# A change to a kernel

A Trainium2 kernel in raw Bass for eight cores. Each change is traced through the code before it is run; then its result is given, and at the end why.

## The inputs

From the reference program:

~~~python
kernel_name = 'mk_seq_preln_d1_jaxref_1024_e7882f'
def setup_inputs(seed: int = 0):
    np.random.seed(seed)
    _w = jnp.asarray
    def _L0_attn_setup():
        import jax, jax.numpy as jnp
        import numpy as np
        import math
        EMBED_DIM = 1024
        NUM_HEADS = 16
        NUM_KV_HEADS = 16
        DEPTH = 12
        HEAD_DIM = EMBED_DIM // NUM_HEADS // 2
        LAMBDA_INIT = 0.8 - 0.6 * math.exp(-0.3 * DEPTH)
        EPS = 1e-05
        THETA = 0.0001
        def rope(q):
            b, s, h, d = q.shape
            pos = jnp.arange(s, dtype=jnp.float32)[:, None]
            freq = 1.0 / THETA ** (2.0 * jnp.arange(d // 2, dtype=jnp.float32) / d)
            ang = pos * freq
            cos = jnp.cos(ang)[None, :, None, :].astype(q.dtype)
            sin = jnp.sin(ang)[None, :, None, :].astype(q.dtype)
            qr = q.reshape(b, s, h, d // 2, 2)
            q0, q1 = (qr[..., 0], qr[..., 1])
            out = jnp.stack([q0 * cos - q1 * sin, q0 * sin + q1 * cos], axis=-1)
            return out.reshape(q.shape)
        key = jax.random.key(seed)
        ks = jax.random.split(key, 10)
        d = EMBED_DIM
        sd = 1.0 / math.sqrt(d)
        return {'x': jax.random.normal(ks[0], (1, 2048, d), dtype=jnp.float32), 'Wq': jax.random.normal(ks[1], (d, d), dtype=jnp.float32) * sd, 'Wk': jax.random.normal(ks[2], (d, d), dtype=jnp.float32) * sd, 'Wv': jax.random.normal(ks[3], (d, d), dtype=jnp.float32) * sd, 'Wo': jax.random.normal(ks[4], (d, d), dtype=jnp.float32) * sd, 'lambda_q1': jax.random.normal(ks[5], (HEAD_DIM,), dtype=jnp.float32) * 0.1, 'lambda_k1': jax.random.normal(ks[6], (HEAD_DIM,), dtype=jnp.float32) * 0.1, 'lambda_q2': jax.random.normal(ks[7], (HEAD_DIM,), dtype=jnp.float32) * 0.1, 'lambda_k2': jax.random.normal(ks[8], (HEAD_DIM,), dtype=jnp.float32) * 0.1, 'subln_g': jnp.ones((2 * HEAD_DIM,), dtype=jnp.float32)}
    _L0_attn_in = _L0_attn_setup()
    def _L0_ffn_setup():
        import jax, jax.numpy as jnp
        import numpy as np
        B, S, D, E = (4, 4096, 1024, 8)
        key = jax.random.key(seed)
        ks = jax.random.split(key, 6)
        scale = 1.0 / np.sqrt(D)
        return {'tokens': jax.random.normal(ks[0], (B, S, D), dtype=jnp.float32), 'gate_w': jax.random.normal(ks[1], (D, E), dtype=jnp.float32) * scale, 'w0': jax.random.normal(ks[2], (D, D), dtype=jnp.float32) * scale, 'b0': jax.random.normal(ks[3], (D,), dtype=jnp.float32) * 0.01, 'w1': jax.random.normal(ks[4], (D, D), dtype=jnp.float32) * scale, 'b1': jax.random.normal(ks[5], (D,), dtype=jnp.float32) * 0.01}
    _L0_ffn_in = _L0_ffn_setup()
    _d = {
        "L0_attn_x": _L0_attn_in["x"],
        "L0_attn_Wq": _L0_attn_in["Wq"],
        "L0_attn_Wk": _L0_attn_in["Wk"],
        "L0_attn_Wv": _L0_attn_in["Wv"],
        "L0_attn_Wo": _L0_attn_in["Wo"],
        "L0_attn_lambda_q1": _L0_attn_in["lambda_q1"],
        "L0_attn_lambda_k1": _L0_attn_in["lambda_k1"],
        "L0_attn_lambda_q2": _L0_attn_in["lambda_q2"],
        "L0_attn_lambda_k2": _L0_attn_in["lambda_k2"],
        "L0_attn_subln_g": _L0_attn_in["subln_g"],
        "L0_ffn_gate_w": _L0_ffn_in["gate_w"],
        "L0_ffn_w0": _L0_ffn_in["w0"],
        "L0_ffn_b0": _L0_ffn_in["b0"],
        "L0_ffn_w1": _L0_ffn_in["w1"],
        "L0_ffn_b1": _L0_ffn_in["b1"],
    }
    _x0 = _d["L0_attn_x"]
    _d["L0_attn_x"] = jax.random.normal(jax.random.fold_in(jax.random.key(seed), 1), (4, 4096, 1024), dtype=_x0.dtype)
    del _x0
    return _d
~~~

## The kernel

This version passes the check below. Parts that the changes do not touch are left out, as marked.

~~~python
import numpy as np
import ml_dtypes
import concourse.bass as bass
import concourse.mybir as mybir
from concourse.bass_utils import run_bass_kernel_spmd
from contextlib import ExitStack
F32 = mybir.dt.float32
BF16 = mybir.dt.bfloat16
I32 = mybir.dt.int32
AF = mybir.ActivationFunctionType
ALU = mybir.AluOpType
AX = mybir.AxisListType
B, S, D = 4, 4096, 1024
QT = 2048
NT = 32
NCH = 8
LAMBDA_INIT = 0.8 - 0.6 * float(np.exp(-3.6))
EPS = 1e-5
SCALE = float(1.0 / np.sqrt(32.0))
NU = 32
US = 2 * NT
NTL = NU * US
RING = 12
GROUP = 4
XB = 8
# ... lines 26 to 32 stand in the diff
        self.n = 0
    def up(self, by=1):
        self.n += by
        return self.n
def unit_order():
    order = [(p, qc) for p in range(4) for qc in range(3)]
    order += [(p, qc) for qc in range(2) for p in (4, 5)]
    order += [(p, qc) for qc in range(2) for p in (6, 7)]
# ... lines 41 to 80 left out
def burst_of(u, ls):
    slot, r = ls // 8, ls % 8
    places = (3, 4, 7) if slot == 3 and norm_of(u) else BURSTS
    return (slot, places.index(r)) if u < NU and r in places else (None, None)
def tail_slot(u, k):
    for c in range(3):
        if 0 <= 8 * u + k - TAIL_AT[c] < 34:
            return c, 8 * u + k - TAIL_AT[c]
    return None, None
# ... lines 90 to 102 left out
def part_of(u, ls):
    slot, b = burst_of(u, ls)
# ... lines 105 to 116 left out
def value_order():
    values, sums, k, g = [], [], 0, 0
    for i in range(NTL + US):
        u, ls = i // US, i % US
# ... lines 121 to 145 left out
def use_numbers():
    use, rot = {}, {}
    def add(label):
# ... lines 149 to 169 left out
        for ls in range(US):
# ... lines 171 to 179 left out
USE, ROT, FIRST_MAIN, FIRST_END = use_numbers()
VALUES, SUMS = value_order()
def stored_all(kind, q, b):
    return 32 * sum(1 for k, r in ROT.items() if k[:2] == (kind, q) and r % 2 == b)
def square_set(q, ev):
    if q == 0:
        return ((0, None), (0, ("n", 0, 0)), (1, None))[ev]
    return ((0, ("n", 0, 1) if q == 1 else ("n", q - 1, 2)),
            (1, ("n", 0, 2) if q == 1 else ("n", q - 1, 1)),
            (0, ("n", q, 0)))[ev]
def build_program():
    nc = bass.Bass("TRN2", target_bir_lowering=False)
    def din(name, shape, dt=F32):
        return nc.dram_tensor(name, shape, dt, kind="ExternalInput").ap()
    def dint(name, shape, dt=BF16):
        return nc.dram_tensor(name, shape, dt, kind="Internal").ap()
# ... lines 196 to 205 left out
    gvec_d = din("gvec", [128, 1])
    lamv_d = din("lamv", [1, 128])
# ... lines 208 to 210 left out
    identf_d = din("identf", [128, 128])
    ones32_d = din("ones32", [128, 32], BF16)
    blk8_d = din("blk8", [128, 32], BF16)
    out_d = nc.dram_tensor("out", [QT, D], F32, kind="ExternalOutput").ap()
    K_s = dint("K_s", [4, 2, 128, S])
    Q_s = dint("Q_s", [4, 2, 128, QT])
    V_s = dint("V_s", [8, 128, NT * 128])
# ... lines 218 to 220 left out
    def sem(name):
        return st.enter_context(nc.semaphore(name))
# ... lines 223 to 226 left out
    s_cst = sem("s_cst")
# ... lines 228 to 230 left out
    s_wk = sem("s_wk")
    s_wq = sem("s_wq")
    s_wv = sem("s_wv")
# ... lines 234 to 238 left out
    s_h = sem("s_h")
    s_tr = sem("s_tr")
    s_ht = sem("s_ht")
    s_pu = sem("s_pu")
    s_pe = sem("s_pe")
    s_re = sem("s_re")
    s_rt = sem("s_rt")
    s_sqt = sem("s_sqt")
    s_sqv = sem("s_sqv")
    s_kst = [[sem(f"s_kst{q}_{b}") for b in range(2)] for q in range(4)]
    s_qst = [[sem(f"s_qst{q}_{b}") for b in range(2)] for q in range(4)]
    s_vst = [[sem(f"s_vst{q}_{b}") for b in range(2)] for q in range(4)]
    s_mp = sem("s_mp")
    s_ml = sem("s_ml")
    s_ms = sem("s_ms")
    s_mr = sem("s_mr")
    s_mst = sem("s_mst")
    s_kz = sem("s_kz")
# ... lines 257 to 262 stand in the diff
    s_zb = sem("s_zb")
    s_xy = sem("s_xy")
    s_zf = sem("s_zf")
    s_cu = sem("s_cu")
    s_cl = sem("s_cl")
    s_cr = sem("s_cr")
    s_can = sem("s_can")
# ... lines 270 to 289 left out
    identb = sb(st, "identb_s", [128, 128], BF16)
    identf = sb(st, "identf_s", [128, 128], F32)
    ones32 = sb(st, "ones32_s", [128, 32], BF16)
    blk8 = sb(st, "blk8_s", [128, 32], BF16)
    ones8 = sb(st, "ones8", [8, 512], BF16)
    gvec = sb(st, "gvec_s", [128, 1], F32)
    gg = sb(st, "gg_s", [128, 1], F32)
    lamv = sb(st, "lamv_s", [128, 128], F32)
# ... lines 298 to 300 left out
    mx = sb(st, "mx", [32, 16], F32)
# ... lines 302 to 304 left out
    rst = sb(st, "rst", [128, 16], F32)
    rsp = sb(st, "rsp", [128, 32], F32)
    Kb = [sb(st, f"Kb{i}", [128, S], BF16) for i in range(3)]
# ... lines 308 to 310 left out
    Vb = [sb(st, f"Vb{i}", [128, NT * 128], BF16) for i in range(2)]
    Qb = [[sb(st, f"Qb{i}_{m}", [128, 512], BF16) for m in range(2)] for i in range(3)]
    xs = sb(st, "xs", [128, 512], F32)
    asum = sb(st, "asum", [128, 512], F32)
    zt = sb(st, "zt", [128, 512], F32)
# ... lines 316 to 318 left out
    zm = sb(st, "zm", [128, 16], F32)
    zl = sb(st, "zl", [128, 16], F32)
    zi = sb(st, "zi", [128, 16], F32)
    zrep = zt
    hbs = ExitStack()
    hb = [sb(hbs, f"hb{i}", [128, D], BF16) for i in range(2)]
# ... lines 325 to 342 left out
    tec = sb(p1, "tec", [128, 512], F32)
    tes = sb(p1, "tes", [128, 512], F32)
    tos = sb(p1, "tos", [128, 512], F32)
    toc = sb(p1, "toc", [128, 512], F32)
    Est = [sb(p1, f"Est{i}", [128, 512], BF16) for i in range(2)]
    Ost = [sb(p1, f"Ost{i}", [128, 512], BF16) for i in range(2)]
    sqe = sb(p1, "sqe", [128, 512], BF16)
    sqo = sb(p1, "sqo", [128, 512], BF16)
    sqA = [sb(p1, f"sqA{i}", [128, 512], BF16) for i in range(4)]
    sqB = [sb(p1, f"sqB{i}", [128, 512], BF16) for i in range(4)]
# ... lines 353 to 377 left out
    trb = [ps(pro, f"trb{i}", [128, 1024], BF16) for i in range(2)]
# ... lines 379 to 398 left out
    def taken_before(label):
# ... lines 400 to 405 left out
        return USE[LAST_OUT[2 + n] if n < 6 else LAST[n - 6]] + 1
# ... lines 407 to 410 left out
    def sync_program(sp):
        def load_tile(t):
            if t >= XB:
                sp.wait_ge(s_h, t - XB + 1)
            sp.dma_start(out=xb[t % XB][:, :], in_=x_d[t * 128:(t + 1) * 128, :]
                         ).then_inc(s_xld[t % XB], 16)
        load_tile(0)
# ... lines 418 to 429 stand in the diff
                    sp.dma_start(out=dst[:, i * 1024:(i + 1) * 1024],
                                 in_=src[:, i * 1024:(i + 1) * 1024]).then_inc(s_tab[i], 16)
        def load_keys(u, m):
# ... lines 433 to 440 stand in the diff
            if ks >= 3:
                sp.wait_ge(s_smm, key_end(ks - 3))
            for hd in range(2):
                m8 = 4 * (p % 2) + 2 * hd + m
                for e in range(2):
                    r = 64 * hd + 16 * e
                    sp.dma_start(out=Kb[b][r:r + 16, :], in_=K_s[q, e, m8 * 16:m8 * 16 + 16, :]
                                 ).then_inc(s_kld[b], 16)
        def load_values(u):
            vs, p = value_seq(u), unit(u)[0]
            for i in range(2):
                sp.wait_ge(s_vst[p // 2][i], 128)
            if vs >= 2:
                sp.wait_ge(s_satt, value_end(vs - 2))
            sp.dma_start(out=Vb[vs % 2][:, :], in_=V_s[p, :, :]).then_inc(s_vld[vs % 2], 16)
        def load_queries(u):
            p, qc = unit(u)
            q, b = p // 2, u % 3
            for i in range(2):
                if stored_all("q", q, i) > 0:
                    sp.wait_ge(s_qst[q][i], stored_all("q", q, i))
            if u >= 3:
                sp.wait_ge(s_smm, US * (u - 2))
            for m in range(2):
                for hd in range(2):
                    m8 = 4 * (p % 2) + 2 * hd + m
                    for e in range(2):
                        r = 64 * hd + 16 * e
                        sp.dma_start(out=Qb[b][m][r:r + 16, :],
                                     in_=Q_s[q, e, m8 * 16:m8 * 16 + 16, qc * 512:qc * 512 + 512]
                                     ).then_inc(s_qld[b], 16)
        def load_shifts(u):
            p = unit(u)[0]
            q, b = p // 2, u % 3
            sp.wait_ge(s_mst, 16 * (q + 1))
            for m in range(2):
                for hd in range(2):
                    m8 = 4 * (p % 2) + 2 * hd + m
                    sp.dma_start(out=Qb[b][m][64 * hd + 32:64 * hd + 33, :],
                                 in_=M_s[q, m8:m8 + 1, :]).then_inc(s_qld[b], 16)
        def load_chunk(c):
            n = NCH if c < 3 else NCH - 1
            for b in range(2):
                sp.wait_ge(s_ast[c][b], chunk_stored(c, b, NU - 1 if c < 3 else NU - 2))
            if c == 0:
                sp.wait_ge(s_w2, 16)
            else:
                sp.wait_ge(s_pu, USE[("wo", c - 1, 3, 1)] + 1)
            sp.dma_start(out=attT.rearrange("p (g t) -> p g t", g=NCH)[:, 0:n, :],
                         in_=attn_v[:, 0:n, c * 512:(c + 1) * 512]).then_inc(s_atl, 16)
            for t in range(4):
                if c >= 1:
# ... lines 493 to 499 stand in the diff
            load_queries(u)
            if new:
                load_values(u)
            load_shifts(u)
            if new:
                load_keys(u, 1)
            if u in CHUNK_AT:
                load_chunk(CHUNK_AT[u])
        load_chunk(3)
        for t in range(4):
            for h in range(2):
                sp.wait_ge(s_y, 28 + 2 * t + h + 1)
                sp.dma_start(out=out_d[3 * 512 + t * 128:3 * 512 + t * 128 + 128, h * 512:h * 512 + 512],
                             in_=zb[t][:, h * 512:h * 512 + 512]).then_inc(s_fin[t], 16)
        for t in range(4):
            sp.wait_ge(s_out[t], 48)
            sp.wait_ge(s_fin[t], 32)
    def tensor_program(te):
        te.wait_ge(s_idb, 16)
        def open_use(label):
            if taken_before(label) > 0:
                te.wait_ge(s_pe, taken_before(label))
            return bank_of(label)
        def project(label, lo, hi):
            kind, q = label[0], label[1]
# ... lines 525 to 527 left out
            if kind == "v":
                for n in range(2 * lo, 2 * hi):
                    tl, cc = n // NCH, n % NCH
                    tok = cc * S + (2 * label[2] + tl) * 128
                    mm = te.matmul(bank.rearrange("p (r t c) -> p r t c", r=2, t=2)[:, :, tl, :],
# ... lines 533 to 535 left out
            else:
                c, e = label[2], label[3]
                w = wk if kind == "k" else wq
                for cc in range(lo, hi):
                    mm = te.matmul(bank[:, :], w[:, cc * 256 + e * 128:cc * 256 + e * 128 + 128],
                                   hT[:, cc * S + c * 512:cc * S + c * 512 + 512],
                                   start=(cc == 0), stop=(cc == NCH - 1), skip_group_check=True)
            if hi == NCH:
                mm.then_inc(s_pu, 1)
        def norms(q, ev):
            bank = open_use(("n", q, ev))
            sq = (sqA, sqB)[square_set(q, ev)[0]]
            c0 = 4 if ev == 1 else 0
            te.wait_ge(s_sqv, ROT[("q", q, 3) if ev == 2 else ("k", q, c0 + 3)] + 1)
            for j in range(4):
                mm = te.matmul(bank[32 * j:32 * j + 32, :], blk8[:, :], sq[j][:, :],
# ... lines 552 to 566 stand in the diff
            if part == 0:
# ... lines 568 to 573 stand in the diff
            elif part >= 2:
                project(("v", 0, 2 * c + part - 2), 0, NCH)
            if c == 4 and part == 1:
                te.wait_ge(s_cst, 80)
                norms(0, 0)
                norms(0, 2)
        norms(0, 1)
        te.wait_ge(s_pe, FIRST_MAIN)
        def score_tile(i):
            u, m, j = i // US, i // NT % 2, i % NT
            p = i % 2
# ... lines 585 to 591 stand in the diff
                r = 64 * hd
                for kh in range(2):
                    k0 = j * 128 + kh * 64
                    mm = te.matmul(psS[kh * 64:kh * 64 + 64, p * 1024 + hd * 512:p * 1024 + hd * 512 + 512],
                                   Kb[ks % 3][r:r + 64, k0:k0 + 64], Qb[u % 3][m][r:r + 64, :],
                                   start=True, stop=True, tile_position=(r, kh * 64))
            mm.then_inc(s_smm, 1)
        def value_tile(k):
            n, j = k // NT, k % NT
            vs, p0 = value_seq(n // 2), k % RING * 1024
            if j == 0:
# ... lines 603 to 608 stand in the diff
                for hd in range(2):
                    mm = te.matmul(bank[hd * 64:hd * 64 + 64, :],
                                   Vb[vs % 2][r:r + 64, j * 128 + hd * 64:j * 128 + hd * 64 + 64],
                                   pt[r:r + 64, p0 + hd * 512:p0 + hd * 512 + 512],
                                   start=(j == 0), stop=(j == NT - 1), tile_position=(r, hd * 64),
                                   skip_group_check=True)
            mm.then_inc(s_satt, 1)
        def sum_tiles(g):
            k = GROUP * g
            n, j = k // NT, k % NT
# ... lines 619 to 621 left out
            for q in range(GROUP):
                p0 = (k + q) % RING * 1024
                for hd in range(2):
                    c0 = 64 * (q % 2) + 32 * hd
                    mm = te.matmul(psZ[c0:c0 + 32, :], ones32[:, :],
# ... lines 627 to 629 left out
            mm.then_inc(s_zb, 1)
        def out_proj(label, lo, hi):
# ... lines 632 to 636 left out
            for cc in range(lo, hi):
                mm = te.matmul(bank[:, :], attT[:, cc * 512 + t * 128:cc * 512 + t * 128 + 128],
# ... lines 639 to 642 left out
        def turn_h2(label, lo, hi):
# ... lines 644 to 647 left out
            for j in range(lo // 2, hi // 2):
                f = (4 * a + j) * 128
                mm = te.transpose(bank[:, j * 128:j * 128 + 128], h2[t % 2][:, f:f + 128], identf[:, :])
            if hi == NCH:
                mm.then_inc(s_pu, 1)
        def gate(label, lo, hi):
# ... lines 654 to 659 left out
            for cc in range(lo, hi):
                mm = te.matmul(bank[:, 0:8], h2f[t % 2][:, cc * 128:cc * 128 + 128],
# ... lines 662 to 665 left out
        def expert(label, lo, hi):
# ... lines 667 to 670 left out
            for cc in range(lo, hi):
                mm = te.matmul(bank[:, :], h2T[t][:, cc * 128:cc * 128 + 128],
# ... lines 673 to 676 left out
        def side(label, lo, hi):
            kind = label[0]
# ... lines 679 to 688 left out
        for i in range(NTL + US):
            u, ls = i // US, i % US
# ... lines 691 to 701 left out
        def last_proj(t, h, lo, hi):
            bank = bank_of(("wo", 3, t, h))
            for cc in range(lo, hi):
                mm = te.matmul(bank[:, :], attT[:, cc * 512 + t * 128:cc * 512 + t * 128 + 128],
# ... lines 706 to 708 left out
        def turn_last(t):
            te.wait_ge(s_h2, 12 + t + 1)
            for a, bank in ((0, psX), (1, psY)):
# ... lines 712 to 715 left out
                for j in range(4):
                    f = (4 * a + j) * 128
                    mm = te.transpose(bank[:, j * 128:j * 128 + 128], h2[t % 2][:, f:f + 128],
# ... lines 719 to 741 left out
    def vector_program(ve):
        dv = Count()
        def step(inst):
            inst.then_inc(s_dv, 1)
            ve.wait_ge(s_dv, dv.up())
        def inverse_root(y, x, a):
            step(ve.tensor_scalar(y.bitcast(I32), x.bitcast(I32), -0.5, ROOT_BITS, op0=ALU.mult,
                                  op1=ALU.add))
            for _ in range(3):
                step(ve.scalar_tensor_tensor(a, y, -0.5, y, op0=ALU.mult, op1=ALU.mult))
                step(ve.tensor_tensor(a, a, x, op=ALU.mult))
                step(ve.scalar_tensor_tensor(y, a, 1.5, y, op0=ALU.add, op1=ALU.mult))
# ... lines 754 to 780 left out
        def rotate(label):
            kind, q, c, e = label
# ... lines 783 to 793 left out
            else:
                ve.tensor_tensor(tos[:, :], bank[:, :], sn, op=ALU.mult)
                ve.tensor_tensor(toc[:, :], bank[:, :], cs, op=ALU.mult).then_inc(s_pe, 1)
        def keep_values(label):
            _, q, vt = label
            ve.wait_ge(s_pu, USE[label] + 1)
            if vt >= 2:
                ve.wait_ge(s_vst[q][vt % 2], 16 * (vt // 2))
            elif q >= 1:
                ve.wait_ge(s_vst[q - 1][vt % 2], 128)
            ve.tensor_copy(vst[vt % 2][:, :], bank_of(label)[:, :]).then_inc(s_pe, 1)
        def largest(q, ev):
            label = ("n", q, ev)
            ve.wait_ge(s_pu, USE[label] + 1)
            ve.reduce_max(red[:, :], bank_of(label)[:, :], axis=AX.X).then_inc(s_pe, 1)
            ve.wait_ge(s_pe, USE[label] + 1)
            for j in range(4):
                i = ve.tensor_copy(mx[:, 4 * ev + j:4 * ev + j + 1], red[32 * j:32 * j + 32, :])
            step(i)
        def shift_product():
            ve.reduce_max(mx[:, 12:13], mx[:, 0:8], axis=AX.X)
            step(ve.reduce_max(mx[:, 13:14], mx[:, 8:12], axis=AX.X))
            ve.tensor_tensor(mx[:, 14:15], mx[:, 12:13], mx[:, 13:14], op=ALU.mult).then_inc(s_mp, 1)
        def shift_row(q):
            ve.wait_ge(s_ms, q + 1)
            if q >= 1:
# ... lines 820 to 836 stand in the diff
                continue
# ... lines 838 to 853 stand in the diff
                ve.wait_ge(s_can, n // 2)
            ve.wait_ge(s_zb, (n + 1) * NT // GROUP)
            ve.transpose(zt[:, :], psZ[:, :]).then_inc(s_zf, 1)
            ve.wait_ge(s_zf, n + 1)
        def take_values(n):
            ve.wait_ge(s_satt, (n + 1) * NT)
            step(ve.tensor_copy(xs[:, :], psX[:, :]))
            ve.tensor_tensor(asum[:, :], xs[:, :], psY[:, :], op=ALU.add).then_inc(s_xy, 1)
        def invert():
            zt3 = zt.rearrange("p (b r) -> p b r", r=32)
            step(ve.tensor_tensor(zr[0:64, :], zt3[0:64, :, 0], zt3[64:128, :, 0], op=ALU.add))
            step(ve.reciprocal(zr[0:64, :], zr[0:64, :]))
# ... lines 866 to 872 left out
        def first_map(u):
            ve.wait_ge(s_xy, 2 * u + 1)
            step(ve.tensor_tensor(t1[u % 2][:, :], asum[:, :], zrep[:, :], op=ALU.mult))
        def second_map(u):
            ve.wait_ge(s_xy, 2 * u + 2)
            step(ve.tensor_tensor(xs[:, :], asum[:, :], zrep[:, :], op=ALU.mult))
            step(ve.scalar_tensor_tensor(t1[u % 2][:, :], xs[:, :], lamneg[:, 0:1], t1[u % 2][:, :],
                                         op0=ALU.mult, op1=ALU.add))
        def turn_squares(u):
            step(ve.tensor_tensor(xs[:, :], t1[u % 2][:, :], t1[u % 2][:, :], op=ALU.mult))
            step(ve.transpose(zt[:, :], xs[:, :]))
        def mean_square(u):
            step(ve.reduce_sum(zp[:, :], zt.rearrange("p (b r) -> p b r", r=32)[:, :, :], axis=AX.X))
            for g in range(4):
                h0 = 64 * (g // 2)
# ... lines 888 to 900 stand in the diff
                ve.wait_ge(s_ast[qc][u % 2], chunk_stored(qc, u % 2, u - 2))
            dst = anbuf[u % 2][:, :]
            if u == NU - 1:
                ve.wait_ge(s_pu, USE[("wo", 2, 3, 1)] + 1)
                dst = attT[:, (NCH - 1) * 512:NCH * 512]
            ve.scalar_tensor_tensor(dst, t1[u % 2][:, :], gg[:, 0:1], zrep[:, :],
                                    op0=ALU.mult, op1=ALU.mult).then_inc(s_can, 1)
        def add_residual(label):
            _, c, t, h = label
            ve.wait_ge(s_pu, USE[label] + 1)
            ve.wait_ge(s_x1l[t], 16 * (c + 1))
            ve.tensor_tensor(x1[t][:, h * 512:h * 512 + 512], bank_of(label)[:, :],
                             x1[t][:, h * 512:h * 512 + 512], op=ALU.add).then_inc(s_pe, 1)
        def keep_turned(label):
            _, c, t, a = label
            ve.wait_ge(s_pu, USE[label] + 1)
            if 4 * c + t >= 2:
                ve.wait_ge(s_h2t, 2 * (4 * c + t - 2) + a + 1)
            ve.tensor_copy(h2f[t % 2][:, a * 512:a * 512 + 512], bank_of(label)[:, :]
                           ).then_inc(s_pe, 1)
        def keep_logits(label):
            _, c, t = label
            ve.wait_ge(s_pu, USE[label] + 1)
            ve.tensor_copy(lg[:, 8 * t:8 * t + 8], bank_of(label)[:, 0:8]).then_inc(s_pe, 1)
        def keep_expert(label):
# ... lines 926 to 931 left out
            ve.tensor_tensor(zb[t][:, h * 512:h * 512 + 512], bank_of(label)[:, :],
                             bbc[e][:, h * 512:h * 512 + 512], op=ALU.add).then_inc(s_pe, 1)
        def take(label):
            kind = label[0]
# ... lines 936 to 941 left out
            elif kind == "t":
                keep_turned(label)
            elif kind == "g":
                keep_logits(label)
            else:
                keep_expert(label)
        def stats2(c, t):
            ve.wait_ge(s_pe, USE[("wo", c, t, 1)] + 1)
            ve.bn_stats(bst[:, 0:6], x1[t][:, 0:512])
            step(ve.bn_stats(bst[:, 6:12], x1[t][:, 512:1024]))
            step(ve.bn_aggr(mv[:, 2 * t:2 * t + 2], bst[:, 0:12]))
# ... lines 953 to 959 stand in the diff
                ve.wait_ge(s_pu, USE[("t", ct[0], ct[1], 1)] + 1)
            ve.tensor_scalar(h2[t % 2][:, :], x1[t][:, :], mv[:, 2 * t:2 * t + 1], rst[:, 4 + t:5 + t],
                             op0=ALU.subtract, op1=ALU.mult).then_inc(s_h2, 1)
        def first_choice(c):
            lg3 = lg.rearrange("p (t e) -> p t e", e=8)
            ve.wait_ge(s_pe, USE[("g", c, 3)] + 1)
            step(ve.reduce_max(gs[:, 0:4], lg3, axis=AX.X))
            m1 = gs[:, 0:4].unsqueeze(2).to_broadcast([128, 4, 8])
            ve.tensor_tensor(lgd.rearrange("p (t e) -> p t e", e=8)[:, :, :], lg3, m1,
                             op=ALU.subtract).then_inc(s_g1, 1)
            ve.tensor_tensor(gs[:, 4:8], lg3[:, :, 0], gs[:, 0:4], op=ALU.is_equal)
            step(ve.tensor_tensor(lgm.rearrange("p (t e) -> p t e", e=8)[:, :, :], lg3, m1,
# ... lines 972 to 992 left out
        def add_expert(c, e, t):
            dst = (x1[t], zb[t])[e]
# ... lines 995 to 1016 left out
        for i in range(NTL + US):
            u, ls = i // US, i % US
            if ls == 1 and u >= 1:
                take_sums(2 * u - 1)
            if ls == 33 and u < NU:
                take_sums(2 * u)
            if ls == 3 and u >= 1:
                take_values(2 * u - 1)
            if ls == 35 and u < NU:
                take_values(2 * u)
            label, lo, hi = part_of(u, ls)
# ... lines 1028 to 1033 stand in the diff
                invert()
                spread(zq)
            if ls == 8 and u >= 1:
                second_map(u - 1)
# ... lines 1038 to 1044 stand in the diff
            if u < NU and ls == NORM_STEP and norm_of(u):
                largest(norm_of(u)[0], norm_of(u)[1])
                if norm_of(u)[1] == 2:
                    shift_product()
            if ls == 28 and u >= 1:
                finish_unit(u - 1)
            if ls == 31 and u < NU and norm_of(u) and norm_of(u)[1] == 2:
                shift_row(norm_of(u)[0])
        def stats_last(t):
            ve.wait_ge(s_pe, USE[("wo", 3, t, 1)] + 1)
            ve.bn_stats(bst[:, 0:6], x1[t][:, 0:512])
            step(ve.bn_stats(bst[:, 6:12], x1[t][:, 512:1024]))
# ... lines 1057 to 1059 left out
        def add_half(t, h):
# ... lines 1061 to 1064 left out
            ve.scalar_tensor_tensor(zb[t][:, f], zb[t][:, f], gs[:, 36 + t:37 + t], x1[t][:, f],
                                    op0=ALU.mult, op1=ALU.add).then_inc(s_y, 1)
# ... lines 1067 to 1089 left out
    def scalar_program(sc):
        def lambda_exps():
            sc.wait_ge(s_lam, 1)
            sc.activation(lamr[:, 2:3], lamr[:, 0:1], AF.Exp)
            sc.activation(lamr[:, 3:4], lamr[:, 1:2], AF.Exp).then_inc(s_lam, 1)
        def rstd(t):
            a = t % XB
            sc.wait_ge(s_var, t + 1)
            sc.activation(rsp[:, 24 + a:25 + a], rsp[:, a:a + 1], AF.Ln).then_inc(s_lnl, 1)
# ... lines 1099 to 1101 left out
        def normalize(t):
            a, b = t % XB, t % 2
            sc.wait_ge(s_nmr, t + 1)
            if t >= 2:
                sc.wait_ge(s_tr, t - 1)
            sc.activation(hb[b][:, :], xb[a][:, :], AF.Identity, bias=rsp[:, 16 + a:17 + a],
                          scale=rsp[:, 8 + a:9 + a]).then_inc(s_h, 1)
        def keep_turned(t):
            sc.wait_ge(s_tr, t + 1)
            sc.copy(hT_v[:, :, t * 128:(t + 1) * 128],
                    trb[t % 2].rearrange("p (c f) -> p c f", c=NCH)[:, :, :]).then_inc(s_ht, 1)
# ... lines 1113 to 1124 stand in the diff
            sc.wait_ge(s_mp, q + 1)
# ... lines 1126 to 1137 stand in the diff
            sc.wait_ge(s_g2, c + 1)
            sc.activation(gs[:, 40:44], gs[:, 16:20], AF.Exp).then_inc(s_ge, 1)
        def tanh_half(c, e, t):
            sc.wait_ge(s_pe, USE[("e", c, e, t, 1)] + 1)
            if c == 3:
                sc.wait_ge(s_h2t, 32)
            elif e == 0 and t < 2:
                sc.wait_ge(s_pu, USE[("t", c, t + 2, 1)] + 1)
            else:
                sc.wait_ge(s_y, 8 * c + 4 * e + t - 1)
            sc.activation(tanh_of(c, e, t)[:, :], zb[t][:, :], AF.Tanh, scale=0.5).then_inc(s_sil, 1)
# ... lines 1149 to 1156 left out
        sc.wait_ge(s_pe, FIRST_MAIN)
        for i in range(NTL + US):
            u, ls = i // US, i % US
            p, r = i % 2, i % RING
            if i < NTL:
                sc.wait_ge(s_smm, i + 1)
                if i >= RING and (i - RING) % GROUP == 0:
                    sc.wait_ge(s_zb, (i - RING) // GROUP + 1)
# ... lines 1165 to 1170 stand in the diff
            if b == 1 and tail_slot(u, slot)[0] is not None:
                between(*tail_slot(u, slot))
        def normalize_last(t):
            sc.wait_ge(s_v2, t + 1)
            sc.activation(rst[:, 8 + t:9 + t], rst[:, t:t + 1], AF.Ln).then_inc(s_l2, 1)
            sc.activation(mv[:, 8 + t:9 + t], mv[:, 2 * t:2 * t + 1], AF.Identity, scale=-1.0
                          ).then_inc(s_nm, 1)
            sc.wait_ge(s_l2, t + 1)
            sc.activation(rst[:, 4 + t:5 + t], rst[:, 8 + t:9 + t], AF.Exp, scale=-0.5
# ... lines 1180 to 1182 left out
            sc.activation(rst[:, 12 + t:13 + t], mv[:, 8 + t:9 + t], AF.Identity,
                          scale=rst[:, 4 + t:5 + t]).then_inc(s_nm, 1)
# ... lines 1185 to 1189 left out
            sc.activation(h2[t % 2][:, :], x1[t][:, :], AF.Identity, bias=rst[:, 12 + t:13 + t],
                          scale=rst[:, 4 + t:5 + t]).then_inc(s_h2, 1)
# ... lines 1192 to 1212 left out
    def gpsimd_program(gp):
        def load_weight(kind, q):
            dst, src, done = {"k": (wk, wk_d, s_wk), "q": (wq, wq_d, s_wq), "v": (wv, wv_d, s_wv)}[kind]
            if q >= 1:
                last = {"k": ("k", q - 1, 7, 1), "q": ("q", q - 1, 3, 1), "v": ("v", q - 1, 15)}
                gp.wait_ge(s_pu, USE[last[kind]] + 1)
            gp.dma_start(out=dst.rearrange("p (c f) -> p c f", c=NCH)[:, :, :],
                         in_=src.rearrange("(c p) f -> p c f", p=128)[:, :, q * 256:q * 256 + 256]
                         ).then_inc(done, 16)
        for kind in "kqv":
            load_weight(kind, 0)
        for b in range(3):
            gp.memset(Kb[b][:, :], 1.0)
            for m in range(2):
                i = gp.memset(Qb[b][m][:, :], 0.0)
        i.then_inc(s_kz, 1)
        stored = [None, None]
        def rotate(kind, q, c):
# ... lines 1231 to 1241 stand in the diff
            for e, src in ((0, Est[b]), (1, Ost[b])):
                gp.dma_start(out=dram[q, e, :, c * 512:c * 512 + 512], in_=src[:, :]
# ... lines 1244 to 1249 stand in the diff
            sq = (sqA, sqB)[square_set(q, ev)[0]][c % 4]
            gp.tensor_tensor(sqe[:, :], Est[b][:, :], Est[b][:, :], op=ALU.mult)
            gp.tensor_tensor(sqo[:, :], Ost[b][:, :], Ost[b][:, :], op=ALU.mult).then_inc(s_sqt, 1)
            gp.wait_ge(s_sqt, r + 1)
            gp.tensor_tensor(sq[:, :], sqe[:, :], sqo[:, :], op=ALU.add).then_inc(s_sqv, 1)
            gp.wait_ge(s_sqv, r + 1)
        def store_values(q, vt):
            b = vt % 2
            gp.wait_ge(s_pe, USE[("v", q, vt)] + 1)
            gp.dma_start(out=V_s.rearrange("r p f -> p r f")[:, 2 * q:2 * q + 2, vt * 256:vt * 256 + 256],
                         in_=vst[b].rearrange("p (r f) -> p r f", r=2)[:, :, :]
                         ).then_inc(s_vst[q][b], 16)
        def store_row(q):
# ... lines 1263 to 1275 stand in the diff
            gp.wait_ge(s_can, u + 1)
            gp.dma_start(out=attn_s[p * 128:(p + 1) * 128, qc * 512:qc * 512 + 512],
                         in_=anbuf[u % 2][:, :]).then_inc(s_ast[qc][u % 2], 16)
        def load_last_weights():
            gp.wait_ge(s_pe, USE[("v", 3, 15)] + 1)
            for i in range(2):
                gp.wait_ge(s_vst[3][i], 128)
                gp.wait_ge(s_kst[3][i], 128)
                gp.wait_ge(s_qst[3][i], 64)
            gp.wait_ge(s_mst, 64)
            for dst, src in ((wo, wo_d), (wT[0], w0_d), (wT[1], w1_d)):
                gp.dma_start(out=dst.rearrange("p (c f) -> p c f", c=NCH)[:, :, :],
                             in_=src.rearrange("(c p) f -> p c f", p=128)).then_inc(s_w2, 16)
            for dst, src in ((bbc[0], b0_d), (bbc[1], b1_d)):
                gp.dma_start(out=dst[:, :], in_=src[0:1, :].partition_broadcast(128)).then_inc(s_w2, 16)
            gp.dma_start(out=gwf.rearrange("p (c e) -> p c e", c=NCH)[:, :, :],
                         in_=gw_d.rearrange("(c p) e -> p c e", p=128)).then_inc(s_w2, 16)
        def cast_turned(c, t, a):
            if c < 3:
                gp.wait_ge(s_pe, USE[("t", c, t, a)] + 1)
            else:
                gp.wait_ge(s_te, 2 * t + a + 1)
            if c >= 1 and a == 0:
                gp.wait_ge(s_pu, USE[("e", c - 1, 1, t, 1)] + 1)
# ... lines 1300 to 1358 left out
def kernel(L0_attn_x, L0_attn_Wq, L0_attn_Wk, L0_attn_Wv, L0_attn_Wo,
# ... lines 1360 to 1364 left out
    lamv = np.concatenate([f32(L0_attn_lambda_q1), f32(L0_attn_lambda_k1),
# ... lines 1366 to 1368 left out
    shared = {
# ... lines 1370 to 1373 left out
        "gvec": np.tile(f32(L0_attn_subln_g), 2).reshape(128, 1), "lamv": lamv,
        "identb": ident.astype(ml_dtypes.bfloat16), "identf": ident,
        "ones32": np.ones((128, 32), dtype=np.float32).astype(ml_dtypes.bfloat16),
        "blk8": np.tile(np.kron(np.eye(8, dtype=np.float32), np.ones((16, 1), dtype=np.float32)),
# ... lines 1378 to 1398 left out
~~~

## The check

Each version is built for the chip and then run in the instruction-level simulator with its race detector on. The run must end, and the outputs must be finite and agree with the reference within bounds. A version can fail by a data race, a semaphore race, a deadlock, NaN or inf, wrong values, a read of memory that it has not written, or a refusal by the build. The simulator fills memory that was never written with NaN and refuses most reads of bytes that still belong to an earlier tile.

## Change 1, to the kernel above

~~~diff
--- before.py
+++ after.py
@@ -26,7 +26,10 @@
 BURSTS = (2, 4, 7)
 CUTS = (0, 3, 6, NCH)
 NORM_STEP = 25
-ROOT_STEP = 20
+EARLY = (4, 8)
+ROOT_STEPS = (22, 25)
+ROOT_STEP = 24
+NEWTON_FROM = 15
 ROOT_BITS = float(0x5F3759DF)
 class Count:
     def __init__(self):
@@ -257,6 +260,9 @@
     s_kld = [sem(f"s_kld{i}") for i in range(3)]
     s_qld = [sem(f"s_qld{i}") for i in range(3)]
     s_vld = [sem(f"s_vld{i}") for i in range(2)]
+    s_q0 = sem("s_q0")
+    s_kl = sem("s_kl")
+    s_vl = sem("s_vl")
     s_smm = sem("s_smm")
     s_se = sem("s_se")
     s_satt = sem("s_satt")
@@ -418,12 +424,16 @@
         sp.dma_start(out=identb[:, :], in_=identb_d[:, :]).then_inc(s_idb, 16)
         for t in range(1, 4):
             load_tile(t)
-        for dst, src in ((identf, identf_d), (ones32, ones32_d),
-                         (blk8, blk8_d), (gvec, gvec_d)):
-            sp.dma_start(out=dst[:, :], in_=src[:, :]).then_inc(s_cst, 16)
-        sp.dma_start(out=lamv[:, :], in_=lamv_d[0:1, :].partition_broadcast(128)).then_inc(s_cst, 16)
         for t in range(4, NT):
+            if t in (4, 5, 7):
+                sp.wait_ge({4: s_wk, 5: s_wq, 7: s_wv}[t], 16)
             load_tile(t)
+            if t == 9:
+                for dst, src in ((identf, identf_d), (ones32, ones32_d),
+                                 (blk8, blk8_d), (gvec, gvec_d)):
+                    sp.dma_start(out=dst[:, :], in_=src[:, :]).then_inc(s_cst, 16)
+                sp.dma_start(out=lamv[:, :], in_=lamv_d[0:1, :].partition_broadcast(128)
+                             ).then_inc(s_cst, 16)
             if t % 4 == 0 and t < 20:
                 i = t // 4 - 1
                 for dst, src in ((cosT, cos_d), (sinT, sin_d)):
@@ -433,8 +443,6 @@
             ks = key_seq(u, m)
             p = unit(u)[0]
             q, b = p // 2, ks % 3
-            if ks == 0:
-                sp.wait_ge(s_kz, 1)
             for i in range(2):
                 if stored_all("k", q, i) > 0:
                     sp.wait_ge(s_kst[q][i], stored_all("k", q, i))
@@ -493,7 +501,26 @@
                     sp.wait_ge(s_y, 8 * (c - 1) + 4 + t + 1)
                 r = c * 512 + t * 128
                 sp.dma_start(out=x1[t][:, :], in_=x_d[r:r + 128, :]).then_inc(s_x1l[t], 16)
-        for u in range(NU):
+        def load_first():
+            load_queries(0)
+            sp.wait_ge(s_kz, 1)
+            early = 7 * 512
+            for f, n in ((slice(0, early), 1), (slice(early, S), 0)):
+                for i in range(2):
+                    sp.wait_ge(s_kst[0][i], stored_all("k", 0, i) - 32 * n * (i == ROT[("k", 0, 7)] % 2))
+                for hd in range(2):
+                    for e in range(2):
+                        r = 64 * hd + 16 * e
+                        sp.dma_start(out=Kb[0][r:r + 16, f],
+                                     in_=K_s[0, e, 32 * hd:32 * hd + 16, f]
+                                     ).then_inc((s_kl, s_kld[0])[n], 16)
+                for i in range(2):
+                    sp.wait_ge(s_vst[0][i], 128 - 16 * n)
+                sp.dma_start(out=Vb[0][:, f], in_=V_s[0, :, f]
+                             ).then_inc((s_vl, s_vld[0])[n], 16)
+            load_keys(0, 1)
+        load_first()
+        for u in range(1, NU):
             new = FRESH[u]
             if new:
                 load_keys(u, 0)
@@ -552,15 +579,17 @@
                                start=True, stop=True, tile_position=(0, 32 * j),
                                skip_group_check=True)
             mm.then_inc(s_pu, 1)
+        def turn_tile(t):
+            te.wait_ge(s_h, t + 1)
+            if t >= 2:
+                te.wait_ge(s_ht, t - 1)
+            for c in range(NCH):
+                mm = te.transpose(trb[t % 2][:, c * 128:(c + 1) * 128],
+                                  hb[t % 2][:, c * 128:(c + 1) * 128], identb[:, :])
+            mm.then_inc(s_tr, 1)
         for t in range(NT + 4):
-            if t < NT:
-                te.wait_ge(s_h, t + 1)
-                if t >= 2:
-                    te.wait_ge(s_ht, t - 1)
-                for c in range(NCH):
-                    mm = te.transpose(trb[t % 2][:, c * 128:(c + 1) * 128],
-                                      hb[t % 2][:, c * 128:(c + 1) * 128], identb[:, :])
-                mm.then_inc(s_tr, 1)
+            if t < NT and t not in EARLY:
+                turn_tile(t)
             c, part = t // 4 - 1, t % 4
             if c < 0:
                 continue
@@ -568,6 +597,8 @@
                 te.wait_ge(s_ht, 4 * c + 4)
                 project(("k", 0, c, 0), 0, NCH)
                 project(("k", 0, c, 1), 0, NCH)
+                if t in EARLY:
+                    turn_tile(t)
             elif part == 1 and c < 4:
                 project(("q", 0, c, 0), 0, NCH)
                 project(("q", 0, c, 1), 0, NCH)
@@ -585,7 +616,11 @@
             ks = key_seq(u, m)
             if j == 0:
                 te.wait_ge(s_kld[ks % 3], 64 * (ks // 3 + 1))
-                te.wait_ge(s_qld[u % 3], 192 * (u // 3 + 1))
+                te.wait_ge(s_qld[u % 3], 192 * (u // 3 + 1) - 64 * (u % 3 == 0))
+                if i == 0:
+                    te.wait_ge(s_q0, 1)
+            if i == 28:
+                te.wait_ge(s_kl, 64)
             if i >= 2:
                 te.wait_ge(s_se, i - 1)
             for hd in range(2):
@@ -603,6 +638,8 @@
                 te.wait_ge(s_vld[vs % 2], 16 * (vs // 2 + 1))
                 if n >= 1:
                     te.wait_ge(s_xy, n)
+            if k == 28:
+                te.wait_ge(s_vl, 16)
             te.wait_ge(s_se, k + 1)
             for kh, bank in ((0, psX), (1, psY)):
                 r = 64 * kh
@@ -820,17 +857,45 @@
                 ve.wait_ge(s_mst, 16 * q)
             ve.tensor_scalar(mrow[:, :], ones8[:, :], mx[0:8, 15:16], -1.0, op0=ALU.mult,
                              op1=ALU.mult).then_inc(s_mr, 1)
+        def last_keys():
+            r = ROT[("k", 0, 7)]
+            b = r % 2
+            sq = (sqA, sqB)[square_set(0, 1)[0]][3]
+            ve.wait_ge(s_kst[0][b], stored_all("k", 0, b) - 32)
+            ve.wait_ge(s_sqv, r)
+            ve.wait_ge(s_pe, USE[("k", 0, 7, 1)] + 1)
+            ve.tensor_tensor(Est[b][:, :], tec[:, :], tos[:, :], op=ALU.subtract).then_inc(s_re, 1)
+            ve.tensor_tensor(Ost[b][:, :], tes[:, :], toc[:, :], op=ALU.add).then_inc(s_rt, 1)
+            ve.wait_ge(s_re, r + 1)
+            ve.tensor_tensor(sqe[:, :], Est[b][:, :], Est[b][:, :], op=ALU.mult)
+            ve.wait_ge(s_rt, r + 1)
+            ve.tensor_tensor(sqo[:, :], Ost[b][:, :], Ost[b][:, :], op=ALU.mult).then_inc(s_sqt, 1)
+            ve.wait_ge(s_sqt, r + 1)
+            ve.tensor_tensor(sq[:, :], sqe[:, :], sqo[:, :], op=ALU.add).then_inc(s_sqv, 1)
+        def first_shifts():
+            ve.wait_ge(s_ms, 1)
+            ve.wait_ge(s_kz, 1)
+            step(ve.transpose(zt[0:32, 0:32], mx[:, 15:16].to_broadcast([32, 32])))
+            for m in range(2):
+                for hd in range(2):
+                    m8 = 2 * hd + m
+                    i = ve.tensor_scalar(Qb[0][m][64 * hd + 32:64 * hd + 33, :], ones8[0:1, :],
+                                         zt[0:1, m8:m8 + 1], -1.0, op0=ALU.mult, op1=ALU.mult)
+            i.then_inc(s_q0, 1)
         for t in range(3):
             stats(t)
         shift(0)
-        for t in range(NT + 5):
+        def ahead(t):
             if t + 1 < NT:
                 shift(t + 1)
             if t + 3 < NT:
                 stats(t + 3)
-            if t == 3:
+        for t in range(NT + 5):
+            if not 5 <= t <= 8:
+                ahead(t)
+            if t == 12:
                 lambda_products()
-            if t == 6:
+            if t == 15:
                 lambda_weight()
             c, part = (t - 1) // 4 - 1, (t - 1) % 4
             if c < 0:
@@ -838,16 +903,21 @@
             if part == 0:
                 rotate(("k", 0, c, 0))
                 rotate(("k", 0, c, 1))
+                if c == 7:
+                    last_keys()
             elif part == 1 and c < 4:
                 rotate(("q", 0, c, 0))
                 rotate(("q", 0, c, 1))
             elif part >= 2:
                 keep_values(("v", 0, 2 * c + part - 2))
+            if 5 <= t <= 8:
+                ahead(t)
             if c == 4 and part == 1:
                 largest(0, 0)
                 largest(0, 2)
         largest(0, 1)
         shift_product()
+        first_shifts()
         shift_row(0)
         def take_sums(n):
             if n % 2 == 0 and n >= 2:
@@ -888,13 +958,13 @@
                 step(ve.tensor_tensor(zm[32 * g:32 * g + 32, :], zp[h0:h0 + 32, :],
                                       zp[h0 + 32:h0 + 64, :], op=ALU.add))
             i = ve.tensor_scalar(zm[:, :], zm[:, :], 1.0 / 64, float(EPS), op0=ALU.mult, op1=ALU.add)
-            if u < NU - 1:
+            if NEWTON_FROM <= u < NU - 1:
                 step(i)
             else:
                 i.then_inc(s_cu, 1)
         def finish_unit(u):
-            if u == NU - 1:
-                ve.wait_ge(s_cr, 1)
+            if not NEWTON_FROM <= u < NU - 1:
+                ve.wait_ge(s_cr, min(u, NEWTON_FROM) + 1)
             spread(zi)
             if u >= 2:
                 p, qc = unit(u - 2)
@@ -953,7 +1023,6 @@
             if t == 3:
                 step(ve.tensor_scalar(rst[:, 0:4], mv[:, 0:8].rearrange("p (t k) -> p t k", k=2)[:, :, 1],
                                       float(EPS), None, op0=ALU.add))
-                inverse_root(rst[:, 4:8], rst[:, 0:4], rst[:, 8:12])
         def normalize2(c, t):
             if 4 * c + t >= 2:
                 ct = (c, t - 2) if t >= 2 else (c - 1, t + 2)
@@ -1028,6 +1097,8 @@
             if label and hi == NCH:
                 take(label)
             slot, b = burst_of(u, ls)
+            if b == 1 and tail_slot(u, slot)[1] == 8:
+                inverse_root(rst[:, 4:8], rst[:, 0:4], rst[:, 8:12])
             if b == 2 and tail_slot(u, slot)[0] is not None:
                 after(*tail_slot(u, slot))
             if (ls == 8 and u >= 1) or (ls == 40 and u < NU):
@@ -1038,7 +1109,7 @@
             if ls == 16 and u >= 1:
                 turn_squares(u - 1)
                 mean_square(u - 1)
-            if ls == ROOT_STEP and 1 <= u < NU:
+            if ls == ROOT_STEP and NEWTON_FROM < u < NU:
                 inverse_root(zi[:, :], zm[:, :], zl[:, :])
             if ls == 40 and u < NU:
                 first_map(u)
@@ -1113,12 +1184,14 @@
         rstd(0)
         rstd(1)
         for t in range(NT):
+            if t in EARLY:
+                keep_turned(t - 1)
             normalize(t)
-            if t >= 1:
+            if t >= 1 and t not in EARLY:
                 keep_turned(t - 1)
             if t + 2 < NT:
                 rstd(t + 2)
-            if t == 5:
+            if t == 14:
                 lambda_exps()
         keep_turned(NT - 1)
         def shift_root(q):
@@ -1126,12 +1199,16 @@
             sc.activation(mx[:, 14:15], mx[:, 14:15], AF.Ln).then_inc(s_ml, 1)
             sc.wait_ge(s_ml, q + 1)
             sc.activation(mx[:, 15:16], mx[:, 14:15], AF.Exp, scale=0.5).then_inc(s_ms, 1)
+        def root_log(u):
+            sc.wait_ge(s_cu, u + 1)
+            sc.activation(zl[:, :], zm[:, :], AF.Ln).then_inc(s_cl, 1)
+        def inverse_root(u):
+            sc.wait_ge(s_cl, u + 1)
+            sc.activation(zi[:, :], zl[:, :], AF.Exp, scale=-0.5).then_inc(s_cr, 1)
         def last_root():
             sc.activation(lamr[0:8, 6:7], ones8[:, 0:1], AF.Ln)
-            sc.wait_ge(s_cu, 1)
-            sc.activation(zl[:, :], zm[:, :], AF.Ln).then_inc(s_cl, 1)
-            sc.wait_ge(s_cl, 1)
-            sc.activation(zi[:, :], zl[:, :], AF.Exp, scale=-0.5).then_inc(s_cr, 1)
+            root_log(NEWTON_FROM)
+            inverse_root(NEWTON_FROM)
         def gate_exp(c):
             sc.wait_ge(s_g1, c + 1)
             sc.activation(lgd[:, :], lgd[:, :], AF.Exp).then_inc(s_ge, 1)
@@ -1165,6 +1242,10 @@
                     sc.wait_ge(s_satt, i - RING + GROUP)
                 sc.activation(pt[:, r * 1024:r * 1024 + 1024], psS[:, p * 1024:p * 1024 + 1024],
                               AF.Exp, scale=SCALE).then_inc(s_se, 1)
+            if ls == ROOT_STEPS[0] and 1 <= u <= NEWTON_FROM:
+                root_log(u - 1)
+            if ls == ROOT_STEPS[1] and 1 <= u <= NEWTON_FROM:
+                inverse_root(u - 1)
             if ls == 29 and u < NU and norm_of(u) and norm_of(u)[1] == 2:
                 shift_root(norm_of(u)[0])
             slot, b = burst_of(u, ls)
@@ -1231,11 +1312,13 @@
             r = ROT[(kind, q, c)]
             b = r % 2
             done = (s_kst if kind == "k" else s_qst)[q][b]
-            gp.wait_ge(s_pe, USE[(kind, q, c, 1)] + 1)
-            if stored[b] is not None:
-                gp.wait_ge(stored[b][0], stored[b][1])
-            gp.tensor_tensor(Est[b][:, :], tec[:, :], tos[:, :], op=ALU.subtract).then_inc(s_re, 1)
-            gp.tensor_tensor(Ost[b][:, :], tes[:, :], toc[:, :], op=ALU.add).then_inc(s_rt, 1)
+            here = (kind, q, c) != ("k", 0, 7)
+            if here:
+                gp.wait_ge(s_pe, USE[(kind, q, c, 1)] + 1)
+                if stored[b] is not None:
+                    gp.wait_ge(stored[b][0], stored[b][1])
+                gp.tensor_tensor(Est[b][:, :], tec[:, :], tos[:, :], op=ALU.subtract).then_inc(s_re, 1)
+                gp.tensor_tensor(Ost[b][:, :], tes[:, :], toc[:, :], op=ALU.add).then_inc(s_rt, 1)
             gp.wait_ge(s_re, r + 1)
             gp.wait_ge(s_rt, r + 1)
             dram = K_s if kind == "k" else Q_s
@@ -1244,6 +1327,9 @@
                              ).then_inc(done, 16)
             n = stored[b][1] if stored[b] is not None and stored[b][0] is done else 0
             stored[b] = (done, n + 32)
+            if not here:
+                gp.wait_ge(s_sqv, r + 1)
+                return
             ev = 2 if kind == "q" else c // 4
             if c % 4 == 0 and square_set(q, ev)[1]:
                 gp.wait_ge(s_pu, USE[square_set(q, ev)[1]] + 1)
@@ -1263,13 +1349,15 @@
             gp.wait_ge(s_mr, q + 1)
             gp.dma_start(out=M_s[q, :, :], in_=mrow[:, :]).then_inc(s_mst, 16)
         for c in range(NCH):
+            if c == 7:
+                load_weight("k", 1)
             rotate("k", 0, c)
             if c < 4:
                 rotate("q", 0, c)
             store_values(0, 2 * c)
             store_values(0, 2 * c + 1)
         store_row(0)
-        for kind in "kqv":
+        for kind in "qv":
             load_weight(kind, 1)
         def store_unit(u):
             p, qc = unit(u)
~~~

### Trace

1. Hunks in order.
 - Constants: `EARLY`, `ROOT_STEPS`, `ROOT_STEP = 24`, `NEWTON_FROM = 15`.
 - Semaphores: `s_q0`, `s_kl`, `s_vl`.
 - Sync: x tiles 4, 5, 7 wait for weights; constants load after tile 9; `load_keys` loses its `s_kz` wait; `load_first` replaces unit 0.
 - PE: `turn_tile`, late for tiles 4 and 8; new waits at i = 0, 28 and k = 28; the `s_qld` target drops by 64 when u%3 == 0.
 - Vector: `last_keys` (Est, Ost, sqe, sqo, sq), `first_shifts` (zt, Qb[0]), `ahead` reordered, lambda steps moved, `mean_square`/`finish_unit` split on u, chunk `inverse_root` moved to tail slot 8.
 - Scalar: early `keep_turned`, `lambda_exps` at 14, `root_log`/`inverse_root` for units 0 to 14.
 - GpSimd: k chunk 7 arithmetic skipped; `load_weight("k", 1)` moved ahead of chunk 7.

2. Sync prologue. Tiles 4, 5, 7 need `s_wk`, `s_wq`, `s_wv` at 16; GpSimd issues those three loads first, unconditionally. Tile 9 needs `s_h >= 2`, which needs only tiles 0 to 2. The constants then have a reader at `te.wait_ge(s_cst, 80)` in chunk 4, and `lambda_products` at t = 12; its own wait is not printed. No cycle appears.

3. Does the late `turn_tile` deadlock with the vector reorder? At PE t=4, `s_ht >= 4` needs Scalar's `keep_turned(3)`, now first in Scalar t=4, which needs `s_tr` 4 from PE t=3. Vector t=5 rotates k chunk 0 first, then runs `ahead(5)`. Vector t=6 needs PE t=5, which needs `s_h` 6: `normalize(5)` uses `shift(5)` from `ahead(4)`, already done. Vector t=7 needs `normalize(6)`, so `shift(6)` from `ahead(5)`, done at the end of t=5. Vector t=8 needs `shift(7)` from `ahead(6)`. At t=9 `ahead(9)` runs `shift(10)`, which needs `rstd(10)` at Scalar t=8; that needs `keep_turned(7)`, `normalize(8)` with `shift(8)` from `ahead(7)`, and `stats(10)`, also `ahead(7)`. Every link points backwards.

4. Lambda: products at vector t=12, exps at the end of Scalar t=14, weight at vector t=15. Scalar reaches that point needing `shift(14)` and `stats(16)` from `ahead(13)`. Vector's `shift(16)` in `ahead(15)` needs `rstd(16)`, issued in Scalar t=14 before the exps. The same 3/5/6 spacing holds, nine later.

5. `last_keys`. Rotation order k0,q0,...,k3,q3,k4,k5,k6,k7 gives r = 11, b = 1. `stored_all("k",0,1)` is 64 (k5, k7), so the wait is 32: k5's two stores out of Est[1]/Ost[1] are complete. `s_sqv >= 11` puts k6's arithmetic behind, including GpSimd's reads of tec and its use of sqe/sqo. Vector raises `s_re`, `s_rt`, `s_sqt`, `s_sqv` from 11 to 12. GpSimd waits for 12 on `s_re` and `s_rt` before storing, and 12 on `s_sqv` before returning, so its next increments come after. `stored[1]` becomes 64, matching k7. Two engines share these counters, but never concurrently.

6. Is the wk reload too early? It waits `s_pu` at `USE[("k",0,7,1)] + 1`, the last read of wk for q=0. Can that wait starve GpSimd? PE's chunk 7 needs banks taken by Vector, whose earlier `keep_values` wait for stores GpSimd issued at c ≤ 6. No cycle.

7. `load_first`: `load_queries(0)` now precedes the `s_kz` wait. Could it overtake the Qb memset? It waits `s_qst[0][1] >= 128`; those stores are issued after GpSimd's rotation raised `s_re`. GpSimd completion means all eight cores finished, and each core reaches the rotation after its memset share, so the memsets have landed. Afterwards `s_kz` covers Kb.

8. Split loads. Early n=1: `s_kst[0]` waits are 192 and 64-32 = 32, i.e. k0 to k6; k7's store cannot supply that 32 because `last_keys` waited for it. V waits 112 each: vt 0 to 13, 14*256 = 3584 columns; vt 14 reuses its buffer only after 12's store. Is the tuple swapped? `(s_kl, s_kld[0])[1]` is `s_kld[0]`, so early raises `s_kld[0]` by 64, late raises `s_kl` by 64; V likewise. Tile 28 starts at 3584, where PE waits `s_kl` 64 and `s_vl` 16. Source rows 32*hd equal m8*16 with m8 = 2*hd. The indices fit.

9. Query counts: unit 0 gives 8*16 = 128 with no shifts; PE waits 192-64 = 128. Unit 3: 128+192 = 320 = 384-64. Units 1 and 2 keep 192.

10. `first_shifts`: mx[:, 15] is written on all 32 rows by Scalar (`s_ms`). The 32x32 transpose puts head m8 at zt[0, m8], and `step` orders its readers. Both inputs start at partition 0; outputs are rows 32 and 96, disjoint from the DMA rows 0-31 and 64-95. `s_kz` orders the memset, `s_q0` the PE read. Unit 3's shift load follows through `s_smm >= 64`. The values get the same bf16 rounding as mrow.

11. Root split. Units 0..14 raise `s_cu` to 15; Scalar at u = 1..15 does log at ls 22 and exp at 25, targets 1..15. Vector roots run for u = 16..31 on units 15..30. Unit 31 uses target 16 on `s_cu`, `s_cl`, `s_cr`; `min(31,15)+1` agrees. zm is rewritten only after `finish_unit` waited `s_cr`; zi is rewritten only after the next `s_cu`, raised behind `spread(zi)`. Could Scalar at ls 22 block Vector before ls 16? Vector's printed work there needs exps already issued and bursts at ls ≤ 15; Scalar's `between` calls at ls 4, 12, 20 precede 22. `finish_unit` at ls 28 follows Scalar's 25. The tensor loop's exact placement is left out, but six steps of margin stand.

12. Tail root: removed from `stats2` at t=3, rerun at tail slot 8, burst 1. Eight output projections fill slots 0..7, so the last statistics plausibly finish at slot 7's `after`, and slot 8's `after` is burst 2. The body of `after` is left out, so whether `normalize2(c,0)` runs earlier cannot be shown. Nothing printed contradicts it.

13. Weighing: the riskiest new access is `load_queries(0)` ahead of `s_kz`, closed by `sp.wait_ge(s_qst[q][i], stored_all("q", q, i))`. The shared rotation counters close too. The unseen `after` schedule and tensor loop leave some doubt. A pass is forecast.

Verdict before the run: it passes the check (chance of passing: 80 in 100).

### Result

The version passed the check. It also gave the right result on a Trainium2 chip.

## Why change 1 passed

A near version failed with a semaphore race:

~~~text
SemaphoreRace: SP (I-140) increments semaphore 161:s_kld0 from 64 to 80 and is not ordered after PE (I-1991)'s wait for it >= 64, which can be met by SP (I-131) (incremented it to 16), SP (I-132) (incremented it to 32), SP (I-133) (incremented it to 48), SP (I-134) (incremented it to 64) and also by SP (I-132) (incremented it to 32), SP (I-133) (incremented it to 48), SP (I-134) (incremented it to 64) and this update: on hardware the wait may pass after either.
~~~

From that version to this one:

~~~diff
--- before.py
+++ after.py
@@ -262,4 +262,6 @@
     s_vld = [sem(f"s_vld{i}") for i in range(2)]
     s_q0 = sem("s_q0")
+    s_kl = sem("s_kl")
+    s_vl = sem("s_vl")
     s_smm = sem("s_smm")
     s_se = sem("s_se")
@@ -511,8 +513,10 @@
                         r = 64 * hd + 16 * e
                         sp.dma_start(out=Kb[0][r:r + 16, f],
-                                     in_=K_s[0, e, 32 * hd:32 * hd + 16, f]).then_inc(s_kld[0], 16)
+                                     in_=K_s[0, e, 32 * hd:32 * hd + 16, f]
+                                     ).then_inc((s_kl, s_kld[0])[n], 16)
                 for i in range(2):
                     sp.wait_ge(s_vst[0][i], 128 - 16 * n)
-                sp.dma_start(out=Vb[0][:, f], in_=V_s[0, :, f]).then_inc(s_vld[0], 16)
+                sp.dma_start(out=Vb[0][:, f], in_=V_s[0, :, f]
+                             ).then_inc((s_vl, s_vld[0])[n], 16)
             load_keys(0, 1)
         load_first()
@@ -612,10 +616,10 @@
             ks = key_seq(u, m)
             if j == 0:
-                te.wait_ge(s_kld[ks % 3], 64 * (ks // 3 + 1 + (ks % 3 == 0 and i > 0)))
+                te.wait_ge(s_kld[ks % 3], 64 * (ks // 3 + 1))
                 te.wait_ge(s_qld[u % 3], 192 * (u // 3 + 1) - 64 * (u % 3 == 0))
                 if i == 0:
                     te.wait_ge(s_q0, 1)
             if i == 28:
-                te.wait_ge(s_kld[0], 128)
+                te.wait_ge(s_kl, 64)
             if i >= 2:
                 te.wait_ge(s_se, i - 1)
@@ -632,9 +636,9 @@
             vs, p0 = value_seq(n // 2), k % RING * 1024
             if j == 0:
-                te.wait_ge(s_vld[vs % 2], 16 * (vs // 2 + 1 + (vs % 2 == 0 and k > 0)))
+                te.wait_ge(s_vld[vs % 2], 16 * (vs // 2 + 1))
                 if n >= 1:
                     te.wait_ge(s_xy, n)
             if k == 28:
-                te.wait_ge(s_vld[0], 32)
+                te.wait_ge(s_vl, 16)
             te.wait_ge(s_se, k + 1)
             for kh, bank in ((0, psX), (1, psY)):
~~~

The easiest place to break is the split load of unit 0. SP issues the late slice without first waiting for the early slice to land, so both sets of DMAs can be in flight together.

`.then_inc((s_kl, s_kld[0])[n], 16)` keeps the counts apart. Early keys are four DMAs, 4 × 16 = 64, all on `s_kld[0]`. Late keys put their 64 on `s_kl`, which PE awaits at `i == 28`. Values split the same way, 16 on `s_vld[0]` and 16 on `s_vl`. The next increment of `s_kld[0]` is at ks = 3, after SP's `sp.wait_ge(s_smm, key_end(ks - 3))`, and `s_smm` rises only from matmuls behind PE's wait.

The near version put both slices on `s_kld[0]`. Its message shows I-131 to I-134 taking the count to 64 and I-140, likely the first late key load, taking it to 80. PE's wait for 64 could therefore be met by I-132, I-133, I-134 and I-140 with I-131 unfinished, so matmuls could read early key rows not yet landed. The values had the same form on `s_vld[0]`; the message does not name them.

The rule comes from the message, and the Trainium skill's DMA page agrees: two in-flight DMAs sharing one semaphore can satisfy a wait before the first has fully landed.

The trace in hindsight. The forecast was right. Step 8 came closest to the deciding lines: it recounted which slice raises `s_kld[0]` and which raises `s_kl`, 64 each, and matched the waits at tile 28. It never asked whether a late increment could meet the early wait, so the risk that sank the near version was closed only by the counts. Step 13 put the greatest risk at `load_queries(0)` ahead of `s_kz`; that closure is sound.



Step 12 rested on the unprinted body of `after` and a guess ("plausibly finish at slot 7's `after`"); step 11 on the tensor loop's unprinted placement, and step 2 on an unprinted wait in `lambda_products`. The passing run met no fault in those places.

To carry over. When one load is split into an early and a late DMA batch with separate waits, check that each late increment is ordered after the early wait, or after the increments which that wait counts; if it is ordered after neither and both batches can still be in flight together at the early wait, give the two batches separate semaphores, or have the issuing engine wait for the early batch before it issues the late one.
